# A change to a kernel

A Trainium2 kernel in raw Bass. Each change is traced through the code before it is run; then its result is given, and at the end why.

## The inputs

From the reference program:

~~~python
kernel_name = 'mk_adaln_d2_jaxref_r4_f5a8ec'
~~~

The reference program's inputs, by name, type and shape:

~~~text
L0_attn_x: float32 [1, 2048, 512]
L0_attn_Wq: float32 [512, 512]
L0_attn_bq: float32 [512]
L0_attn_Wk: float32 [512, 64]
L0_attn_bk: float32 [64]
L0_attn_Wv: float32 [512, 64]
L0_attn_bv: float32 [64]
L0_attn_Wo: float32 [512, 512]
L0_attn_bo: float32 [512]
L0_ffn_gate_weight: float32 [64, 512]
L0_ffn_gate_up_proj: float32 [64, 384, 512]
L0_ffn_down_proj: float32 [64, 512, 192]
L0_ffn_similarity: float32 [64, 64]
L0_c: float32 [1, 512]
L0_wmod: float32 [512, 3072]
L1_attn_Wq: float32 [512, 512]
L1_attn_bq: float32 [512]
L1_attn_Wkv: float32 [512, 256]
L1_attn_bkv: float32 [256]
L1_attn_Wo: float32 [512, 512]
L1_attn_bo: float32 [512]
L1_ffn_SU_ug: float32 [512]
L1_ffn_SU_dp: float32 [2048]
L1_ffn_Wscale_ug: float32 [4096]
L1_ffn_Wscale_dp: float32 [512]
L1_ffn_W_up: float32 [2048, 512]
L1_ffn_W_gate: float32 [2048, 512]
L1_ffn_W_down: float32 [512, 2048]
L1_c: float32 [1, 512]
L1_wmod: float32 [512, 3072]
~~~

## The kernel

This version passes the check below. Parts that the changes do not touch are left out, as marked.

~~~python
from contextlib import ExitStack
import concourse.bass as bass
from concourse import mybir
ALU = mybir.AluOpType
ACT = mybir.ActivationFunctionType
AX = mybir.AxisListType
F32 = mybir.dt.float32
BF16 = mybir.dt.bfloat16
I32 = mybir.dt.int32
U32 = mybir.dt.uint32
F16 = mybir.dt.float16
P = 128
S, C = 2048, 512
NT = S // P
KC = C // P
HD = 32
HP = P // HD
EPS = 1e-5
# ... lines 19 to 31 left out
RING = 4
NKV1 = 4
# ... lines 34 to 36 left out
INTER = 2048
FT = INTER // P
GT = 4
GN = GT * P
DVE_M, DVE_W = 12, 9
DVE_F = 21
ARENA = 24120
UPW, DOWNW = KC * 2 * FI, 2 * C
AHEAD = 3
KEPT = RING * (UPW + DOWNW)
# ... lines 47 to 52 stand in the diff
        self.eng, self.sem, self.base, self.k = eng, sem, 0, 0
    def did(self, ins):
        self.k += 1
        ins.then_inc(self.sem, 1)
    def settle(self):
        self.eng.wait_ge(self.sem, self.base + self.k)
    def loop(self, i, per):
        self.first, self.per = self.k, per
        self.base, self.k = i * per + self.first, 0
    def end(self, turns):
        assert self.k == self.per, ("steps a turn", self.k)
        self.base, self.k = 0, self.first + turns * self.per
def wait_tile(eng, sem, per, tile, k=None):
    if isinstance(tile, int) and tile < 0:
        return
    eng.wait_ge(sem, tile * per + (per if k is None else k))
def shift(tile, by):
    return tile + by
# ... lines 71 to 76 left out
def adaln_two_layers(nc, a, out):
    ctx = ExitStack()
    with ctx:
        def sb(name, shape, dt=F32):
            return ctx.enter_context(nc.sbuf_tensor(name, shape, dt))
        def sem(name):
            return ctx.enter_context(nc.semaphore(name))
        def dram(name, shape, dt=F32):
            return nc.dram_tensor(name, shape, dt).ap()
        def phase_semaphores(ph):
            mine = []
            ph.callback(nc.all_engine_barrier)
            ph.callback(nc.clear_and_free_semaphores, mine)
            def psem(name):
                mine.append(nc.alloc_semaphore(name=name))
                return mine[-1]
            return psem
        h_moe = dram("h_moe", [S + P, C + E])
        x_sum = [dram(f"x_sum{b}", [S + P, C]) for b in range(2)]
        x_res = sb("x_res", [P, NT, C])
        mod = sb("mod", [P, 2, 6, C])
        ident = sb("ident", [P, P])
# ... lines 99 to 102 left out
        neg_half = sb("neg_half", [P, 1])
        route = sb("route", [P, 8 * C])
        had = sb("had", [P, P])
        iota_row = sb("iota_row", [P, E])
        iota_col = sb("iota_col", [P, 1])
        slot_iota = sb("slot_iota", [P, SLOTS], F16)
        tok_f = sb("tok_f", [P, NT])
        down_scale = sb("down_scale", [P, C])
# ... lines 111 to 116 stand in the diff
        psum = [ctx.enter_context(nc.psum_tensor(f"bank{i}", [P, 512], F32)) for i in range(8)]
        class Carver:
# ... lines 119 to 131 left out
        NHEAD = C // HD
# ... lines 133 to 141 left out
        class Routed:
            def __init__(self):
# ... lines 144 to 153 left out
                pairs = lambda at: route[:, at:at + NT * E].rearrange("p (i n) -> p i n", n=P)
# ... lines 155 to 179 left out
        with ExitStack() as ph, nc.Block() as block:
            psem = phase_semaphores(ph)
# ... lines 182 to 191 left out
            c_in, consts_in, c_done, c_wide, mod_mm, mod_out, dve_steps, pool_steps = (
                psem(n) for n in
# ... lines 194 to 247 left out
        with ExitStack() as ph, nc.Block() as block:
            psem = phase_semaphores(ph)
# ... lines 250 to 257 left out
            h, hT = cv(C), cv(KC, P)
# ... lines 259 to 337 left out
                def turn(g, f, s, p, w, z):
                    if s is not None:
                        sp.wait_ge(kv_out, last_block(s) + 1)
                        sp.wait_ge(ready, 1)
                        if s >= 2:
                            sp.wait_ge(o_mm, 4 * (s - 1))
                        for win in range(2):
                            for at, blk, rows in pieces(s, win):
                                for to in (at, W0 + at):
                                    sp.dma_start(vw[to:to + rows.stop - rows.start, s % 2, win, :, 0:HD], vrow[rows, blk]).then_inc(vw_in[s % 2], 16)
                        sp.dma_start(x_sum[1][s * P:(s + 1) * P], zero[:, 0:C]).then_inc(filled, 16)
                        if s == 0:
                            for b in range(2):
                                sp.dma_start(x_sum[b][S:S + P], zero[:, 0:C]).then_inc(filled, 16)
                            sp.dma_start(h_moe[S:S + P], zero).then_inc(filled, 16)
                        if s >= NT - 2 - WMB and s < NT - 2:
                            sp.dma_start(routed.wm[:, s - (NT - 2 - WMB)], wmods[s - (NT - 2 - WMB)]).then_inc(wm_in, 16)
                    if z is not None:
                        sp.wait_ge(h2_done, z + 1)
                        sp.dma_start(h_moe[z * P:(z + 1) * P, 0:C], h2[:, z % 2]).then_inc(h2_stored[z % 2], 16)
                        sp.dma_start(x_sum[0][z * P:(z + 1) * P], x_res[:, z]).then_inc(x_kept, 16)
                    if f == NB - 1:
                        sp.wait_ge(xhat1, NB)
                        sp.dma_start(wd[:], a["ffn_down"]).then_inc(wd_in, 16)
# ... lines 362 to 375 left out
                def turn(g, f, s, p, w, z):
                    if z is not None:
                        b = z % 2
                        pool.wait_ge(xhat2, z + 1)
                        st.did(nc.gpsimd.tensor_tensor(h2[:, b], h2[:, b], mod[:, 0, 4], ALU.mult))
                        st.settle()
                        nc.gpsimd.tensor_tensor(h2[:, b], h2[:, b], mod[:, 0, 3], ALU.add).then_inc(h2_done, 1)
                    if w is not None:
                        pool.wait_ge(ready, 2)
                        pool.wait_ge(x_in, 16)
                        nc.gpsimd.tensor_tensor(x_res[:, w], x_res[:, w], bo, ALU.add).then_inc(x_pre, 1)
                    if g is not None:
                        pool.wait_ge(stats1, g + 1)
                        nc.gpsimd.tensor_tensor(r1[:, 1:2], st1[:, 7:8], neg_half[:], ALU.pow).then_inc(rstd1, 1)
                        pool.wait_ge(xhat1, g + 1)
                        st.did(nc.gpsimd.tensor_tensor(h, h, mod[:, 0, 1], ALU.mult))
                        st.settle()
                        nc.gpsimd.tensor_tensor(h, h, mod[:, 0, 0], ALU.add).then_inc(h_done, 1)
                    if w is not None:
                        pool.wait_ge(x_out, w + 1)
                        nc.gpsimd.tensor_tensor(r2[:, 1:2], st2[:, 7:8], neg_half[:], ALU.pow).then_inc(rstd2, 1)
                schedule(turn)
            @block.scalar
            def _(act):
                def exps(pair):
                    act.wait_ge(lg_shift, pair + 1)
                    two = lg[:, pair % 2]
# ... lines 403 to 540 left out
            def _(dve):
                st = Steps(dve, dve_steps)
                def absorb():
                    st.settle()
                    st.did(nc.vector.memset(spare[0:1], 0.0))
# ... lines 546 to 573 left out
                def shift_pair(pair):
                    two = lg[:, pair % 2]
# ... lines 576 to 579 left out
                def choose(pair):
                    two = lg[:, pair % 2]
# ... lines 582 to 690 left out
        with ExitStack() as ph, nc.Block() as block:
            psem = phase_semaphores(ph)
# ... lines 693 to 716 left out
            below = cv(2 * E)
# ... lines 718 to 971 left out
        with ExitStack() as ph, nc.Block() as block:
            psem = phase_semaphores(ph)
# ... lines 974 to 993 left out
            w_in = [psem(f"m_w_in{r}") for r in range(RING)]
# ... lines 995 to 1000 left out
                def tile(t):
                    return (t, t % 2, t // 2) if t >= 0 else None
# ... lines 1003 to 1053 left out
            def _(pool):
# ... lines 1055 to 1057 left out
                def turn(before, g, after):
                    if after is not None:
                        t, b, _ = after
                        wait_tile(pool, w_read, 1, shift(t, -2))
                        wait_tile(pool, xT_mm, 1, shift(t, -2))
                        pool.sem_inc(slots_known, 1)
                        slots = slot_rows[:, t:t + 1] if isinstance(t, int) and t < 2 else st_tok[:, b]
                        nc.gpsimd.indirect_dma_start(out=xg[:, b], out_offset=None, in_=h_moe,
                                                     in_offset=bass.IndirectOffsetOnAxis(ap=slots, axis=0)).then_inc(x_in[b], 16)
                    if before is not None:
                        t, b, _ = before
                        if not isinstance(t, int) or t >= 2:
                            wait_tile(pool, y_out, 1, shift(t, -2))
                            pool.sem_inc(rows_known, 1)
                            add_rows(b)
                used = schedule(pool, turn)
                pairs = (used + 1) // 2
# ... lines 1075 to 1124 left out
                def turn(before, g, after):
                    if before is not None:
                        t, b, _ = before
                        wait_tile(act, hT_mm, 1, t)
                        wait_tile(act, y_mm, 1, shift(t, -2), 2)
                        nc.scalar.copy(hiddenT[:, b], psum[4 + b][0:FH, 0:2 * P].rearrange("p (n q) -> p n q", n=2)).then_inc(hT_out, 1)
                    if g is not None:
                        t, b, _ = g
                        wait_tile(act, gu_mm, 1, t)
                        wait_tile(act, hidden_done, 1, shift(t, -2))
                        nc.scalar.activation(gate_act[:, b], psum[2 + b][:, 0:FI], ACT.Silu).then_inc(gate_done, 1)
                    if after is not None:
                        t, b, _ = after
                        wait_tile(act, xT_mm, 1, t)
                        wait_tile(act, gu_mm, 1, shift(t, -2))
                        nc.scalar.copy(xgT[:, b].rearrange("p k n -> p (k n)"), psum[b][:]).then_inc(xT_out, 1)
                schedule(act, turn)
            @block.vector
            def _(dve):
# ... lines 1144 to 1168 left out
                def butterfly(n, src, dst):
                    sv = src.rearrange("p (a two n) c -> p a two n c", two=2, n=n)
                    dv = dst.rearrange("p (a two n) c -> p a two n c", two=2, n=n)
# ... lines 1172 to 1184 left out
                def turn(before, g, after):
                    if after is not None:
                        e = dve.value_load(tile_expert[0:1, bass.ds(after[0], 1)], min_val=0, max_val=E - 1)
                    if g is not None:
                        t, b, _ = g
                        wait_tile(dve, gate_done, 1, t)
                        wait_tile(dve, hT_mm, 1, shift(t, -2))
                        wait_tile(dve, w_read, 1, t)
                        nc.vector.scalar_tensor_tensor(hidden[:, b], gate_act[:, b], row_w[:, b:b + 1], psum[2 + b][:, FI:2 * FI],
                                                       ALU.mult, ALU.mult).then_inc(hidden_done, 1)
                    if after is not None:
                        t, b, half = after
                        wait_tile(dve, x_in[b], 16, half)
                        wait_tile(dve, hidden_done, 1, shift(t, -2))
                        nc.vector.tensor_copy(st_tok[:, b], column(shift(t, 2)))
                        nc.vector.tensor_copy(row_w[:, b:b + 1], xg[:, b, bass.ds(e + C, 1)]).then_inc(w_read, 1)
                    if before is not None:
                        t, b, half = before
                        wait_tile(dve, y_mm, 1, t, 2)
                        wait_tile(dve, y_added[b], 16, shift(half, -1))
                        nc.vector.tensor_copy(st_dst[:, b], column(t))
                        nc.vector.tensor_tensor(y[:, b], psum[6 + b][:], mod[:, 0, 5], ALU.mult).then_inc(y_out, 1)
# ... lines 1207 to 1235 left out
        with ExitStack() as ph, nc.Block() as block:
            psem = phase_semaphores(ph)
# ... lines 1238 to 1256 left out
            assert cv.at <= TAIL, cv.at
            free = mod[:, 0].rearrange("p j c -> p (j c)")
            oT = free[:, 0:C].rearrange("p (r n) -> p r n", r=HP)
            rb = free[:, C:2 * C]
            hT = free[:, 2 * C:3 * C].rearrange("p (k n) -> p k n", k=KC)
# ... lines 1262 to 1267 stand in the diff
                     "kv_rows", "roped_q", "roped", "qT_mm", "q_in", "kx_done", "kT_mm", "k_in", "s_mm", "mx_done", "meta_sub",
                     "exp_done", "meta_exp", "r_done", "rb_out", "pT_mm", "pT_out", "pM_mm", "pM_out", "o_mm", "o_out", "wo_mm", "x_pre", "x_out",
                     "meta_mm", "v_meta_done", "dve_steps", "pool_steps")
            (ready, x_sums, stats, rstd, xhat, h_done, hT_mm, hT_out, q_mm, q_rows, kv_mm,
             kv_rows, roped_q, roped, qT_mm, q_in, kx_done, kT_mm, k_in, s_mm, mx_done, meta_sub,
             exp_done, meta_exp, r_done, rb_out, pT_mm, pT_out, pM_mm, pM_out, o_mm, o_out, wo_mm, x_pre, x_out,
             meta_mm, v_meta_done, dve_steps, pool_steps) = (psem("b_" + n) for n in names)
            x_in = [psem(f"b_x_in{b}") for b in range(XB)]
            rope_in = [psem(f"b_rope_in{b}") for b in range(2)]
# ... lines 1277 to 1284 stand in the diff
                return (0,) if t == 0 else (0, 1)
            def copies_before(t, c):
                return c if t == 0 else NKV1 + 2 * NKV1 * (t - 1) + 2 * c
# ... lines 1288 to 1290 left out
            def _(sp):
                def rows_in(t):
                    if t >= XB:
                        sp.wait_ge(x_sums, t - XB + 1)
                    sp.dma_start(x_res[:, t], x_sum[0][t * P:(t + 1) * P]).then_inc(x_in[t % XB], 16)
                    sp.dma_start(xb[:, t % XB], x_sum[1][t * P:(t + 1) * P]).then_inc(x_in[t % XB], 16)
# ... lines 1297 to 1303 stand in the diff
                        sp.dma_start(rope[:, y % 2], tables[y]).then_inc(rope_in[y % 2], 16)
# ... lines 1305 to 1312 stand in the diff
                mul = lambda out, x, y: nc.gpsimd.tensor_tensor(out, x, y, ALU.mult)
                def rotate(t, rows, at, n):
                    b = t % 2
                    x = qk[:, b, rows]
                    pairs = x.rearrange("p h (i two) -> p h i two", two=2)
# ... lines 1318 to 1323 left out
                    st.did(mul(x, x, rope[:, b, at].unsqueeze(1).to_broadcast([P, n, HD])))
                    st.settle()
                    return nc.gpsimd.tensor_tensor(x, x, rot[:, rows], ALU.add)
# ... lines 1327 to 1333 stand in the diff
                    if y is not None:
                        pool.wait_ge(stats, y + 1)
                        if y:
                            pool.wait_ge(xhat, y)
                        nc.gpsimd.tensor_tensor(r1[:, 1:2], st1[:, 7:8], neg_half[:], ALU.pow).then_inc(rstd, 1)
                    if p is not None:
                        pool.wait_ge(rope_in[p % 2], 16 * (p // 2 + 1))
                        pool.wait_ge(q_rows, p + 1)
# ... lines 1342 to 1347 stand in the diff
                        st.settle()
                        nc.gpsimd.tensor_tensor(h, h, mod[:, 1, 0], ALU.add).then_inc(h_done, 1)
# ... lines 1350 to 1355 stand in the diff
                copy = nc.scalar.copy
                def exps(t, c):
                    if t >= 2 and c == 0:
                        act.wait_ge(r_done, t - 1)
                    for r in range(HP):
                        n = HP * c + r
                        act.wait_ge(mx_done, NHEAD * t + n + 1)
# ... lines 1363 to 1365 left out
                def copy_pT(t, c):
                    if t and c == 0:
                        act.wait_ge(o_mm, 2 * NKV1 * t)
# ... lines 1369 to 1375 stand in the diff
                            act.wait_ge(o_out, w)
                        copy(rb, b_r[:]).then_inc(rb_out, 1)
                    if p is not None:
                        act.wait_ge(hT_mm, p + 1)
                        if p:
                            act.wait_ge(kv_mm, p)
                        copy(hT.rearrange("p k n -> p (k n)"), bb[:]).then_inc(hT_out, 1)
                    if f is not None:
                        act.wait_ge(qT_mm, f + 1)
                        if f >= 2:
                            act.wait_ge(s_mm, NHEAD * (f - 1))
                        copy(qT[:, f % 2].rearrange("p c n -> p (c n)"), ba[:]).then_inc(q_in, 1)
# ... lines 1388 to 1393 stand in the diff
                                copy(rT, bb[0:NHEAD, 2 * P:3 * P]).then_inc(pM_out, 1)
                                copy(metaT.rearrange("p b n -> p (b n)"), bb[:, 0:2 * P]).then_inc(pM_out, 1)
                            if f is not None:
                                act.wait_ge(kT_mm, f + 1)
                                act.wait_ge(ready, 1)
                                if s is not None:
                                    act.wait_ge(s_mm, NHEAD * (s + 1))
# ... lines 1401 to 1404 left out
                                copy(kT[:, :, at:at + P], fresh).then_inc(k_in, 1)
                        if s is not None:
                            exps(s, c)
                    if s is not None:
                        act.wait_ge(meta_sub, NKV1 * (s + 1))
# ... lines 1410 to 1413 left out
            def _(pe):
                def scores(t, c):
# ... lines 1416 to 1418 left out
                    pe.wait_ge(mx_done, NHEAD * t + HP * c)
# ... lines 1420 to 1422 left out
                def turn_probs(t, c):
                    pe.wait_ge(exp_done, NHEAD * t + HP * c + HP)
# ... lines 1425 to 1427 left out
                    for k in chunks(t):
                        for r in range(HP):
# ... lines 1430 to 1436 stand in the diff
                        pe.wait_ge(h_done, p + 1)
                        if p:
# ... lines 1439 to 1443 left out
                        mm.then_inc(hT_mm, 1)
                    if f is not None:
# ... lines 1446 to 1448 left out
                        for c in range(NKV1):
                            mm = nc.tensor.transpose(ba[:, c * P:(c + 1) * P], qk[:, f % 2, HP * c:HP * c + HP].rearrange("p h d -> p (h d)"), ident[:])
                        mm.then_inc(qT_mm, 1)
# ... lines 1452 to 1457 stand in the diff
                        turn_probs(a, 0)
                    if p is not None:
                        pe.wait_ge(hT_out, p + 1)
# ... lines 1461 to 1467 left out
                    if p is not None:
# ... lines 1469 to 1471 left out
                        mm.then_inc(kv_mm, 1)
# ... lines 1473 to 1486 left out
                    if a is not None:
# ... lines 1488 to 1494 left out
                        nc.tensor.transpose(bb[0:NHEAD, 2 * P:3 * P], rinv, ident[:]).then_inc(pM_mm, 1)
                    if f is not None:
                        pe.wait_ge(kx_done, f + 1)
                        pe.wait_ge(q_in, f + 1)
                        if w is not None:
                            pe.wait_ge(x_out, w + 1)
# ... lines 1501 to 1520 left out
            def _(dve):
                st = Steps(dve, dve_steps)
                def absorb():
                    st.settle()
                    st.did(nc.vector.memset(spare[:, 1:2], 0.0))
# ... lines 1526 to 1533 left out
                def maxima(t, c):
# ... lines 1535 to 1538 left out
                    if t >= 2 and c == 0:
                        dve.wait_ge(exp_done, NHEAD * (t - 1))
                        dve.wait_ge(pM_mm, t - 1)
                    for r in range(HP):
                        n = HP * c + r
                        dve.wait_ge(s_mm, NHEAD * t + n + 1)
                        nc.vector.tensor_tensor_reduce(slot(t, c)[:, r], psum[r][:, 0:KEYS1], mask1[:, kind], -1.0, 3e38, ALU.add, ALU.min,
                                                       accum_out=nmx[:, t % 2, n:n + 1]).then_inc(mx_done, 1)
                    dve.wait_ge(mx_done, NHEAD * t + HP * c + HP)
                    heads = slice(HP * c, HP * c + HP)
                    nc.vector.tensor_tensor(prob_meta[:, t % 2, heads], nmx[:, t % 2, heads].unsqueeze(2).to_broadcast([P, HP, META]),
                                            slot(t, c)[:, :, 0:META], ALU.subtract).then_inc(meta_sub, 1)
                def sums(t):
                    dve.wait_ge(meta_exp, t + 1)
                    dve.wait_ge(exp_done, NHEAD * t + NHEAD)
# ... lines 1554 to 1560 left out
                def join_rows(t):
                    dve.wait_ge(x_in[t % XB], 32 * (t // XB + 1))
                    nc.vector.tensor_tensor(x_res[:, t], x_res[:, t], xb[:, t % XB], ALU.add).then_inc(x_sums, 1)
                def statistics(t):
                    dve.wait_ge(x_sums, t + 1)
                    if t:
                        dve.wait_ge(xhat, t)
                    absorb()
                    st.did(nc.vector.bn_stats(st1[:, 0:6], x_res[:, t]))
                    absorb()
# ... lines 1571 to 1577 stand in the diff
                            dve.wait_ge(wo_mm, w)
                        dve.wait_ge(rb_out, w + 1)
                        nc.vector.tensor_tensor(oT.rearrange("p r n -> p (r n)"), b_o[:], rb, ALU.mult).then_inc(o_out, 1)
# ... lines 1581 to 1584 left out
                    if f is not None:
# ... lines 1586 to 1588 left out
                        nc.vector.tensor_copy(kx[:], qk[:, f % 2, NHEAD:].unsqueeze(2).to_broadcast([P, NKV1, HP, HD])).then_inc(kx_done, 1)
# ... lines 1590 to 1592 left out
                    if p is not None:
                        dve.wait_ge(q_mm, p + 1)
                        if p >= 2:
# ... lines 1596 to 1601 stand in the diff
                        maxima(s, 1)
                    if y is not None:
                        dve.wait_ge(rstd, y + 1)
                        dve.wait_ge(stats, y + 1)
# ... lines 1606 to 1611 stand in the diff
                            dve.wait_ge(o_mm, 2 * NKV1 * (p - VRING + 2))
                        st.did(nc.vector.tensor_tensor(qk[:, p % 2, NHEAD:].rearrange("p h d -> p (h d)"), bb[:, 0:NKV1 * HD], bqk_row[:, C:], ALU.add))
                        st.settle()
                        nc.vector.tensor_tensor(v[:, p % VRING].rearrange("p h d -> p (h d)"), bb[:, NKV1 * HD:2 * NKV1 * HD], bv_row, ALU.add).then_inc(kv_rows, 1)
                    if s is not None:
                        maxima(s, 2)
                    if w is not None:
# ... lines 1619 to 1624 stand in the diff
                dve.wait_ge(x_out, NT)
        with ExitStack() as ph, nc.Block() as block:
            psem = phase_semaphores(ph)
            NG = NT // GT
            FR = mybir.dt.float32r
            scoped.close()
            def fr(name, *shape):
# ... lines 1632 to 1658 stand in the diff
                with eng.Fori(1, NG - 1) as g:
                    if steps:
                        steps.loop(g - 1, per)
                    group(g, False)
                if steps:
                    steps.end(NG - 2)
                group(NG - 1, True)
                finish()
            def tile_at(f):
                return (f - 1) // 3 if f % 3 == 1 and 0 < f < 3 * GT else None
# ... lines 1669 to 1680 stand in the diff
                        if last and f >= FT - RING:
                            break
                        nxt = (f + RING) % FT
                        sp.wait_ge(w_lo_done, g * FT + f + 1)
                        sp.dma_start(raw[:, nxt % RING], a["ffn_up"][nxt]).then_inc(w_in[nxt % RING], 16)
                schedule(sp, lambda: None, group, lambda: None)
            @block.gpsimd
            def _(pool):
                st = Steps(pool, pool_steps)
                def norm(t, b):
                    wait_tile(pool, stats, 1, t)
                    nc.gpsimd.tensor_tensor(r1[:, b:b + 1], st1[:, 7:8], neg_half[:], ALU.pow).then_inc(rstd, 1)
                    wait_tile(pool, xhat, 1, t)
                    st.did(nc.gpsimd.tensor_tensor(h[:, b], h[:, b], mod[:, 1, 4], ALU.mult))
                    st.settle()
# ... lines 1696 to 1706 stand in the diff
                    passes = [(x, y) for (x_h, x_l), (y_h, y_l) in pairs for x, y in ((x_h, y_h), (x_h, y_l), (x_l, y_h))]
                    for n, (x, y) in enumerate(passes):
                        mm = nc.tensor.matmul(bank, x, y, start=(n == 0), stop=(n == len(passes) - 1))
# ... lines 1710 to 1728 stand in the diff
                    n, b = g * FT + f, f % 2
                    wait_tile(pe, in_lo_done, 1, n)
                    if f == 0:
                        wait_tile(pe, y_out, GT, shift(g, -1))
# ... lines 1733 to 1740 left out
                def group(g, last):
                    wait_tile(pe, x_lo_done, KC, g)
                    for f in range(FT):
                        n, b = g * FT + f, f % 2
                        wait_tile(pe, w_lo_done, 1, n)
                        wait_tile(pe, gate_done, 1, shift(n, -1))
                        pair = lambda k, half: ((w_hi[:, b, k, half], w_lo[:, b, k, half]), (x_hi[:, k], x_lo[:, k]))
                        product(gate_bank[:], [pair(k, 0) for k in range(KC)]).then_inc(gate_mm, 1)
                        wait_tile(pe, inner_done, 1, shift(n, -1))
# ... lines 1750 to 1763 left out
                schedule(pe, prepare, group, lambda: down(NG - 1, FT - 1))
            @block.scalar
# ... lines 1766 to 1778 stand in the diff
                    wait_tile(act, up_mm, 1, shift(n, -2))
                    nc.scalar.copy(w_hi[:, f % 2], raw[:, f % RING]).then_inc(w_hi_done, 1)
                def store(g, i):
                    t = g * GT + i
                    wait_tile(act, y_out, 1, t)
                    dst = out_rows[t] if isinstance(t, int) else out_rows[bass.ds(t, 1)].rearrange("o p c -> (o p) c")
# ... lines 1785 to 1792 stand in the diff
                def group(g, last):
                    for f in range(FT):
                        n, b = g * FT + f, f % 2
                        if f < FT - 1:
# ... lines 1797 to 1800 left out
                        wait_tile(act, inner_done, 1, shift(n, -2))
                        nc.scalar.activation(gate_act[:, b], gate_bank[:], ACT.Silu, scale=scales[:, 0, f:f + 1]).then_inc(gate_done, 1)
                        if first(g):
                            nc.scalar.copy(wd_hi[:, f], wd[:, f]).then_inc(wd_hi_done, 1)
                        wait_tile(act, inner_done, 1, n)
                        wait_tile(act, down_mm, 1, shift(n, -2))
                        nc.scalar.copy(in_hi[:, b], inner).then_inc(in_hi_done, 1)
# ... lines 1808 to 1823 left out
            def _(dve):
                st = Steps(dve, dve_steps)
                sub = lambda out, x, y: nc.vector.tensor_tensor(out, x, y, ALU.subtract)
                def absorb():
# ... lines 1828 to 1834 stand in the diff
                    st.did(nc.vector.bn_aggr(st1[:, 6:8], st1[:, 0:6]))
# ... lines 1836 to 1848 stand in the diff
                        st.did(nc.vector.tensor_tensor(dv[:, x, 0], sv[:, x, 0], sv[:, x, 1], ALU.add))
                        st.did(nc.vector.tensor_tensor(dv[:, x, 1], sv[:, x, 0], sv[:, x, 1], ALU.subtract))
                    st.settle()
                    sv, dv = pairs(mixT, 2), pairs(hT, 2)
                    st.did(nc.vector.tensor_tensor(dv[:, 0, 0], sv[:, 0, 0], sv[:, 0, 1], ALU.add))
                    st.settle()
# ... lines 1855 to 1861 stand in the diff
                    sub(w_lo[:, b], raw[:, f % RING], w_hi[:, b].bitcast(F32)).then_inc(w_lo_done, 1)
                def outputs(g):
                    for i in range(GT):
                        t = g * GT + i
                        wait_tile(dve, down_mm, FT, g)
# ... lines 1867 to 1882 stand in the diff
                    for f in range(FT):
                        n, b = g * FT + f, f % 2
                        if f < FT - 1:
# ... lines 1886 to 1893 left out
                        wait_tile(dve, in_lo_done, 1, shift(n, -1))
                        nc.vector.scalar_tensor_tensor(inner, up_bank[:], scales[:, 1, f:f + 1], gate_act[:, b],
                                                       ALU.mult, ALU.mult).then_inc(inner_done, 1)
                        if first(g):
                            wait_tile(dve, wd_hi_done, 1, f)
                            sub(wd_lo[:, f], wd[:, f], wd_hi[:, f].bitcast(F32)).then_inc(wd_lo_done, 1)
                        wait_tile(dve, in_hi_done, 1, n)
                        sub(in_lo[:, b], inner, in_hi[:, b].bitcast(F32)).then_inc(in_lo_done, 1)
# ... lines 1902 to 1916 left out
def constants():
    import numpy as np
    r = np.arange(P)
    had = np.ones((1, 1), np.float32)
    while had.shape[0] < P:
        had = np.block([[had, had], [had, -had]]).astype(np.float32)
    squares = np.stack([np.eye(P), (r[:, None] < r[None, :]), had]).astype(np.float32)
    at = HOP * (r[:, None] // W0)
# ... lines 1925 to 1969 left out
~~~

## The check

Each version is built for the chip and then run in the instruction-level simulator with its race detector on. The run must end, and the outputs must be finite and agree with the reference within bounds. A version can fail by a data race, a semaphore race, a deadlock, NaN or inf, wrong values, a read of memory that it has not written, or a refusal by the build. The simulator fills memory that was never written with NaN and refuses most reads of bytes that still belong to an earlier tile.

## Change 1, to the kernel above

~~~diff
--- before.py
+++ after.py
@@ -47,6 +47,8 @@
 SCRATCH0 = KEPT + NT * E + E + 2 * C
 TAIL = 16820
 TEND = TAIL + NT * E + 2 * E + 2
+RAW = KC * 2 * P
+EARLY = 3
 WMB = 3
 class Steps:
     def __init__(self, eng, sem):
@@ -111,6 +113,7 @@
         slot_rows = sb("slot_rows", [P, SLOTS + 4], I32)
         tile_expert = sb("tile_expert", [1, SLOTS + 2], I32)
         expert_end = sb("expert_end", [1, E], I32)
+        ffn_scales = sb("ffn_scales", [P, 3, FT])
         scoped = ctx.enter_context(ExitStack())
         wd = scoped.enter_context(nc.sbuf_tensor("wd", [P, FT, C], F32))
         arena = scoped.enter_context(nc.sbuf_tensor("arena", [P, ARENA], F32))
@@ -1262,6 +1265,13 @@
             rot = free[:, 3 * C:3 * C + NQK * HD].rearrange("p (h d) -> p h d", h=NQK)
             prob_meta = free[:, 5 * C:6 * C].rearrange("p (b h k) -> p b h k", b=2, h=NHEAD)
             h = down_scale[:]
+            assert EARLY * RAW <= KC * C + KC * 2 * NKV1 * HD
+            hz = route[:, KC * GN:].rearrange("p (i c) -> p i c", i=GT)
+            hzT = route[:, 0:KC * GN].rearrange("p (k n) -> p k n", k=KC)
+            z_st, z_r = cv(GT, 8), cv(GT)
+            assert cv.at <= TAIL, cv.at
+            (z_stats, z_rstd, z_xhat, z_done, zT_mm, zT_out, z_in) = (
+                psem("b_" + n) for n in ("z_stats", "z_rstd", "z_xhat", "z_done", "zT_mm", "zT_out", "z_in"))
             XB, ROWS_AHEAD = 8, 4
             xb = route[:].rearrange("p (b c) -> p b c", b=XB)
             names = ("ready", "x_sums", "stats", "rstd", "xhat", "h_done", "hT_mm", "hT_out", "q_mm", "q_rows", "kv_mm",
@@ -1277,8 +1287,9 @@
             ba, bb, b_o, b_r = psum[6], psum[7], psum[4], psum[5]
             def schedule(turn):
                 tile = lambda t: t if 0 <= t < NT else None
+                first_rows = {NT - 3: (0, 1), NT - 2: (2, 3)}
                 for m in range(-3, NT + 2):
-                    turn(y=tile(m + 3), p=tile(m + 2), f=tile(m + 1), s=tile(m), a=tile(m - 1), w=tile(m - 2))
+                    turn(y=tile(m + 3), p=tile(m + 2), f=tile(m + 1), s=tile(m), a=tile(m - 1), w=tile(m - 2), z=first_rows.get(m, ()))
             def slot(t, c):
                 return prob[:, (HP * t + c) % GROUPS]
             def chunks(t):
@@ -1297,7 +1308,7 @@
                 for t in range(ROWS_AHEAD):
                     rows_in(t)
                 tables = a["rope"].rearrange("(t p) k d -> t p k d", p=P)
-                def turn(y, p, f, s, a, w):
+                def turn(y, p, f, s, a, w, z):
                     if y is not None:
                         if y >= 2:
                             sp.wait_ge(roped, y - 1)
@@ -1305,8 +1316,15 @@
                         if y + ROWS_AHEAD < NT:
                             rows_in(y + ROWS_AHEAD)
                 schedule(turn)
+                sp.dma_start(ffn_scales[:, 0:2], a["ug_cols"]).then_inc(z_in, 16)
+                sp.dma_start(ffn_scales[:, 2], a["su_dp_cols"]).then_inc(z_in, 16)
+                sp.wait_ge(kv_mm, NT)
+                for r in range(EARLY):
+                    at = TAIL + r * RAW
+                    sp.dma_start(arena[:, at:at + RAW].rearrange("p (k h n) -> p k h n", k=KC, h=2), a["ffn_up"][r]).then_inc(z_in, 16)
                 for b in range(2):
                     sp.wait_ge(rope_in[b], 16 * NT // 2)
+                sp.wait_ge(z_in, 16 * (2 + EARLY))
             @block.gpsimd
             def _(pool):
                 st = Steps(pool, pool_steps)
@@ -1327,7 +1345,7 @@
                 st.did(nc.gpsimd.memset(kT[:], 0.0))
                 st.settle()
                 pool.sem_inc(ready, 1)
-                def turn(y, p, f, s, a, w):
+                def turn(y, p, f, s, a, w, z):
                     if w is not None:
                         pool.wait_ge(xhat, w + 1)
                         nc.gpsimd.tensor_tensor(x_res[:, w], x_res[:, w], bo, ALU.add).then_inc(x_pre, 1)
@@ -1342,6 +1360,9 @@
                         if p:
                             pool.wait_ge(roped, p)
                         rotate(p, slice(0, NHEAD), 0, NHEAD).then_inc(roped_q, 1)
+                    for i in z:
+                        pool.wait_ge(z_stats, i + 1)
+                        nc.gpsimd.tensor_tensor(z_r[:, i:i + 1], z_st[:, i, 7:8], neg_half[:], ALU.pow).then_inc(z_rstd, 1)
                     if y is not None:
                         pool.wait_ge(xhat, y + 1)
                         st.did(mul(h, h, mod[:, 1, 1]))
@@ -1350,6 +1371,11 @@
                     if p is not None:
                         pool.wait_ge(kv_rows, p + 1)
                         rotate(p, slice(NHEAD, NQK), 2, NKV1).then_inc(roped, 1)
+                    for i in z:
+                        pool.wait_ge(z_xhat, i + 1)
+                        st.did(mul(hz[:, i], hz[:, i], mod[:, 1, 4]))
+                        st.settle()
+                        nc.gpsimd.tensor_tensor(hz[:, i], hz[:, i], mod[:, 1, 3], ALU.add).then_inc(z_done, 1)
                 schedule(turn)
             @block.scalar
             def _(act):
@@ -1369,7 +1395,7 @@
                     for n, k in enumerate(chunks(t)):
                         act.wait_ge(pT_mm, copies_before(t, c) + n + 1)
                         copy(probT[:, k, c].rearrange("p r n -> p (r n)"), psum[4 + k][:]).then_inc(pT_out, 1)
-                def turn(y, p, f, s, a, w):
+                def turn(y, p, f, s, a, w, z):
                     if w is not None:
                         act.wait_ge(o_mm, 2 * NKV1 * w + HP)
                         if w:
@@ -1388,6 +1414,9 @@
                     for c in range(NKV1):
                         if a is not None:
                             copy_pT(a, c)
+                        if a == NT - 1:
+                            act.wait_ge(zT_mm, c + 1)
+                            copy(hzT[:, :, c * P:(c + 1) * P], psum[c][:].rearrange("p (k n) -> p k n", k=KC)).then_inc(zT_out, 1)
                         if c == NKV1 - 1:
                             if a is not None:
                                 act.wait_ge(pM_mm, a + 1)
@@ -1430,7 +1459,7 @@
                             at = META + P * k
                             mm = nc.tensor.transpose(psum[4 + k][:, r * P:(r + 1) * P], slot(t, c)[:, r, at:at + P], ident[:])
                         mm.then_inc(pT_mm, 1)
-                def turn(y, p, f, s, a, w):
+                def turn(y, p, f, s, a, w, z):
                     if s is not None:
                         scores(s, 0)
                     if p is not None:
@@ -1452,6 +1481,13 @@
                     if f == 0:
                         pe.wait_ge(kv_rows, 1)
                         nc.tensor.matmul(b_r[:, 0:NKV1 * HD], spread, v[0:META, 0].rearrange("p h d -> p (h d)"), start=True, stop=True).then_inc(meta_mm, 1)
+                    if a == NT - 1:
+                        pe.wait_ge(mx_done, NHEAD * NT)
+                        for i in range(GT):
+                            pe.wait_ge(z_done, i + 1)
+                            for k in range(KC):
+                                mm = nc.tensor.transpose(psum[i][:, k * P:(k + 1) * P], hz[:, i, k * P:(k + 1) * P], ident[:])
+                            mm.then_inc(zT_mm, 1)
                     if a is not None:
                         if a == 0:
                             pe.wait_ge(v_meta_done, 1)
@@ -1571,7 +1607,33 @@
                     st.did(nc.vector.bn_aggr(st1[:, 6:8], st1[:, 0:6]))
                     st.settle()
                     nc.vector.tensor_scalar(st1[:, 7:8], st1[:, 7:8], EPS, None, ALU.add).then_inc(stats, 1)
-                def turn(y, p, f, s, a, w):
+                def z_statistics(i):
+                    dve.wait_ge(x_out, i + 1)
+                    absorb()
+                    st.did(nc.vector.bn_stats(z_st[:, i, 0:6], x_res[:, i]))
+                    absorb()
+                    st.did(nc.vector.bn_aggr(z_st[:, i, 6:8], z_st[:, i, 0:6]))
+                    st.settle()
+                    nc.vector.tensor_scalar(z_st[:, i, 7:8], z_st[:, i, 7:8], EPS, None, ALU.add).then_inc(z_stats, 1)
+                def z_rows(i):
+                    dve.wait_ge(z_rstd, i + 1)
+                    dve.wait_ge(z_stats, i + 1)
+                    dve.wait_ge(x_sums, NT)
+                    nc.vector.tensor_scalar(hz[:, i], x_res[:, i], z_st[:, i, 6:7], z_r[:, i:i + 1], ALU.subtract, ALU.mult).then_inc(z_xhat, 1)
+                def mix():
+                    dve.wait_ge(zT_out, GT)
+                    hzM = hz.rearrange("p i c -> p (i c)").rearrange("p (k n) -> p k n", k=KC)
+                    pairs = lambda x, n: x.rearrange("p (x two n) c -> p x two n c", two=2, n=n)
+                    sv, dv = pairs(hzT, 1), pairs(hzM, 1)
+                    for x in range(KC // 2):
+                        st.did(nc.vector.tensor_tensor(dv[:, x, 0], sv[:, x, 0], sv[:, x, 1], ALU.add))
+                        st.did(nc.vector.tensor_tensor(dv[:, x, 1], sv[:, x, 0], sv[:, x, 1], ALU.subtract))
+                    st.settle()
+                    sv, dv = pairs(hzM, 2), pairs(hzT, 2)
+                    st.did(nc.vector.tensor_tensor(dv[:, 0, 0], sv[:, 0, 0], sv[:, 0, 1], ALU.add))
+                    st.did(nc.vector.tensor_tensor(dv[:, 0, 1], sv[:, 0, 0], sv[:, 0, 1], ALU.subtract))
+                    st.settle()
+                def turn(y, p, f, s, a, w, z):
                     if w is not None:
                         dve.wait_ge(o_mm, 2 * NKV1 * (w + 1))
                         if w:
@@ -1596,6 +1658,8 @@
                             dve.wait_ge(qT_mm, p - 1)
                             dve.wait_ge(kx_done, p - 1)
                         nc.vector.tensor_tensor(qk[:, p % 2, 0:NHEAD].rearrange("p h d -> p (h d)"), bb[:], bqk_row[:, 0:C], ALU.add).then_inc(q_rows, 1)
+                    for i in z:
+                        z_statistics(i)
                     if a is not None:
                         sums(a)
                     if s is not None:
@@ -1606,6 +1670,8 @@
                         if y:
                             dve.wait_ge(hT_mm, y)
                         nc.vector.tensor_scalar(h, x_res[:, y], st1[:, 6:7], r1[:, 1:2], ALU.subtract, ALU.mult).then_inc(xhat, 1)
+                    for i in z:
+                        z_rows(i)
                     if p is not None:
                         dve.wait_ge(kv_mm, p + 1)
                         if p >= VRING - 1:
@@ -1619,6 +1685,8 @@
                         dve.wait_ge(wo_mm, w + 1)
                         dve.wait_ge(x_pre, w + 1)
                         nc.vector.tensor_tensor(x_res[:, w], ba[:], x_res[:, w], ALU.add).then_inc(x_out, 1)
+                    if a == NT - 1:
+                        mix()
                     if s is not None:
                         maxima(s, 3)
                 schedule(turn)
@@ -1632,27 +1700,31 @@
                 return ph.enter_context(nc.sbuf_tensor(name, [P, *shape], FR))[:]
             wd_lo, wd_hi = fr("wd_lo", FT, C), fr("wd_hi", FT, C)
             w_hi, w_lo = fr("w_hi", 2, KC, 2, P), fr("w_lo", 2, KC, 2, P)
-            x_hi, x_lo = fr("x_hi", KC, GN), fr("x_lo", KC, GN)
             in_hi, in_lo = fr("in_hi", 2, GN), fr("in_lo", 2, GN)
-            arena = ph.enter_context(nc.sbuf_tensor("ffn_arena", [P, RING * KC * 2 * P + GN + 64], F32))
+            x_hi = fr("x_hi", KC, GN)
+            below = FT * C + 2 * RAW * 2 + 2 * GN * 2 + KC * GN
+            ph.enter_context(nc.sbuf_tensor("ffn_gap", [P, TAIL - below], F32))
+            arena = ph.enter_context(nc.sbuf_tensor("ffn_arena", [P, RING * RAW + GN + 64], F32))
+            x_lo = fr("x_lo", KC, GN)
             cv = Carver()
             raw = cv(RING, KC, 2, P)
             inner = cv(GN)
-            scales, su_dp = cv(2, FT), cv(FT)
+            scales, su_dp = ffn_scales[:, 0:2], ffn_scales[:, 2]
             st1, r1 = cv(8), cv(2)
             spare = cv(1)
             old_mod, old_hot = mod[:, 0], route[:]
             h, y, gate_act = old_mod[:, 0:2], old_mod[:, 2:4], old_mod[:, 4:6]
             hT, mixT = (old_hot[:, n * KC * GN:(n + 1) * KC * GN].rearrange("p (k n) -> p k n", k=KC) for n in range(2))
-            names = ("scale_in", "stats", "rstd", "xhat", "h_done", "hT_mm", "hT_out", "mixed", "xT_mm", "x_hi_done",
+            names = ("stats", "rstd", "xhat", "h_done", "hT_mm", "hT_out", "mixed", "xT_mm", "x_hi_done",
                      "x_lo_done", "w_hi_done", "w_lo_done", "gate_mm", "up_mm", "gate_done", "inner_done", "in_hi_done",
                      "in_lo_done", "wd_hi_done", "wd_lo_done", "down_mm", "y_out", "scaled", "dve_steps", "pool_steps")
-            (scale_in, stats, rstd, xhat, h_done, hT_mm, hT_out, mixed, xT_mm, x_hi_done,
+            (stats, rstd, xhat, h_done, hT_mm, hT_out, mixed, xT_mm, x_hi_done,
              x_lo_done, w_hi_done, w_lo_done, gate_mm, up_mm, gate_done, inner_done, in_hi_done,
              in_lo_done, wd_hi_done, wd_lo_done, down_mm, y_out, scaled, dve_steps, pool_steps) = (psem("f_" + n) for n in names)
             w_in = [psem(f"f_w_in{r}") for r in range(RING)]
             y_stored = [psem(f"f_y_stored{b}") for b in range(2)]
             gate_bank, up_bank = psum[4], psum[5]
+            x_bank = lambda g, k: psum[k] if first(g) else psum[6 + k % 2]
             def schedule(eng, prepare, group, finish, steps=None, per=0):
                 prepare()
                 group(0, False)
@@ -1669,12 +1741,12 @@
             def first(g):
                 return isinstance(g, int) and g == 0
             def landed(eng, g, f):
-                eng.wait_ge(w_in[f % RING], g * (16 * FT // RING) + 16 * (f // RING + 1))
+                early = 1 if f % RING < EARLY else 0
+                if not first(g) or f // RING + 1 > early:
+                    eng.wait_ge(w_in[f % RING], g * (16 * FT // RING) + 16 * (f // RING + 1 - early))
             @block.sync
             def _(sp):
-                sp.dma_start(scales[:], a["ug_cols"]).then_inc(scale_in, 16)
-                sp.dma_start(su_dp, a["su_dp_cols"]).then_inc(scale_in, 16)
-                for r in range(RING):
+                for r in range(EARLY, RING):
                     sp.dma_start(raw[:, r], a["ffn_up"][r]).then_inc(w_in[r], 16)
                 def group(g, last):
                     for f in range(FT):
@@ -1696,11 +1768,11 @@
                     nc.gpsimd.tensor_tensor(h[:, b], h[:, b], mod[:, 1, 3], ALU.add).then_inc(h_done, 1)
                 norm(0, 0)
                 norm(1, 1)
-                with pool.Fori(0, NT // 2 - 1) as i:
+                with pool.Fori(0, (NT - GT) // 2 - 1) as i:
                     st.loop(i, 2)
                     norm(i * 2 + 2, 0)
                     norm(i * 2 + 3, 1)
-                st.end(NT // 2 - 1)
+                st.end((NT - GT) // 2 - 1)
             @block.tensor
             def _(pe):
                 def product(bank, pairs):
@@ -1710,19 +1782,17 @@
                     return mm
                 def transposes(t, i):
                     b = i % 2
-                    wait_tile(pe, h_done, 1, t)
-                    wait_tile(pe, hT_out, 1, shift(t, -2))
+                    wait_tile(pe, h_done, 1, shift(t, -GT))
+                    wait_tile(pe, hT_out, 1, shift(t, -GT - 2))
                     for k in range(KC):
                         mm = nc.tensor.transpose(psum[6 + b][:, k * P:(k + 1) * P], h[:, b, k * P:(k + 1) * P], ident[:])
                     mm.then_inc(hT_mm, 1)
                 def transform(g, k):
-                    wait_tile(pe, mixed, 1, g)
-                    if k >= 2:
+                    wait_tile(pe, mixed, 1, shift(g, -1))
+                    if k >= 2 and not first(g):
                         wait_tile(pe, x_lo_done, KC, g, k - 1)
-                    nc.tensor.matmul(psum[6 + k % 2][:], had[:], hT[:, k], start=True, stop=True).then_inc(xT_mm, 1)
+                    nc.tensor.matmul(x_bank(g, k)[:], had[:], hT[:, k], start=True, stop=True).then_inc(xT_mm, 1)
                 def prepare():
-                    for i in range(GT):
-                        transposes(i, i)
                     for k in range(KC):
                         transform(0, k)
                 def down(g, f):
@@ -1766,13 +1836,13 @@
             def _(act):
                 out_rows = out[0].rearrange("(t p) c -> t p c", p=P)
                 def copy_hT(t, i):
-                    wait_tile(act, hT_mm, 1, t)
+                    wait_tile(act, hT_mm, 1, shift(t, -GT))
                     if i == 0:
                         wait_tile(act, xT_mm, 1, shift(t, -1))
                     nc.scalar.copy(hT[:, :, i * P:(i + 1) * P], psum[6 + i % 2][:].rearrange("p (k n) -> p k n", k=KC)).then_inc(hT_out, 1)
                 def split_x(g, k):
                     wait_tile(act, xT_mm, KC, g, k + 1)
-                    nc.scalar.copy(x_hi[:, k], psum[6 + k % 2][:]).then_inc(x_hi_done, 1)
+                    nc.scalar.copy(x_hi[:, k], x_bank(g, k)[:]).then_inc(x_hi_done, 1)
                 def split_w(g, f):
                     n = g * FT + f
                     landed(act, g, f)
@@ -1785,8 +1855,6 @@
                     act.dma_start(dst, y[:, i % 2]).then_inc(y_stored[i % 2], 16)
                 def prepare():
                     split_w(0, 0)
-                    for i in range(GT):
-                        copy_hT(i, i)
                     for k in range(KC):
                         split_x(0, k)
                     act.wait_ge(scaled, 1)
@@ -1828,7 +1896,7 @@
                     st.settle()
                     st.did(nc.vector.memset(spare[:], 0.0))
                 def stats_of(t):
-                    wait_tile(dve, xhat, 1, shift(t, -1))
+                    wait_tile(dve, xhat, 1, shift(t, -GT - 1))
                     absorb()
                     st.did(nc.vector.bn_stats(st1[:, 0:6], tile_of(x_res, t)))
                     absorb()
@@ -1836,13 +1904,13 @@
                     st.settle()
                     nc.vector.tensor_scalar(st1[:, 7:8], st1[:, 7:8], EPS, None, ALU.add).then_inc(stats, 1)
                 def xhat_of(t, b):
-                    wait_tile(dve, rstd, 1, t)
-                    wait_tile(dve, stats, 1, t)
-                    wait_tile(dve, hT_mm, 1, shift(t, -2))
+                    wait_tile(dve, rstd, 1, shift(t, -GT))
+                    wait_tile(dve, stats, 1, shift(t, -GT))
+                    wait_tile(dve, hT_mm, 1, shift(t, -GT - 2))
                     nc.vector.tensor_scalar(h[:, b], tile_of(x_res, t), st1[:, 6:7], r1[:, b:b + 1],
                                             ALU.subtract, ALU.mult).then_inc(xhat, 1)
                 def mix(g):
-                    wait_tile(dve, hT_out, GT, g)
+                    wait_tile(dve, hT_out, GT, shift(g, -1))
                     pairs = lambda x, n: x.rearrange("p (x two n) c -> p x two n c", two=2, n=n)
                     sv, dv = pairs(hT, 1), pairs(mixT, 1)
                     for x in range(KC // 2):
@@ -1855,7 +1923,7 @@
                     nc.vector.tensor_tensor(dv[:, 0, 1], sv[:, 0, 0], sv[:, 0, 1], ALU.subtract).then_inc(mixed, 1)
                 def rest_x(g, k):
                     wait_tile(dve, x_hi_done, KC, g, k + 1)
-                    sub(x_lo[:, k], psum[6 + k % 2][:], x_hi[:, k].bitcast(F32)).then_inc(x_lo_done, 1)
+                    sub(x_lo[:, k], x_bank(g, k)[:], x_hi[:, k].bitcast(F32)).then_inc(x_lo_done, 1)
                 def rest_w(g, f):
                     n, b = g * FT + f, f % 2
                     wait_tile(dve, w_hi_done, 1, n)
@@ -1867,16 +1935,11 @@
                         wait_tile(dve, y_stored[i % 2], 16, shift(g * (GT // 2) + i // 2, -1))
                         nc.vector.tensor_tensor(y[:, i % 2], psum[i][:], tile_of(x_res, t), ALU.add).then_inc(y_out, 1)
                 def prepare():
-                    dve.wait_ge(scale_in, 32)
                     st.did(nc.vector.tensor_scalar(scales[:], scales[:], float(C) ** -0.5, None, ALU.mult))
                     st.settle()
                     nc.vector.tensor_tensor(scales[:, 1], scales[:, 1], su_dp, ALU.mult).then_inc(scaled, 1)
                     dve.wait_ge(scaled, 1)
                     rest_w(0, 0)
-                    for t in range(GT):
-                        stats_of(t)
-                        xhat_of(t, t % 2)
-                    mix(0)
                     for k in range(KC):
                         rest_x(0, k)
                 def group(g, last):
~~~

### Trace

1. Hunks in order.
- Constants RAW = 4\*2\*128 = 1024 and EARLY = 3.
- `ffn_scales` [P,3,16].
- Second attention phase: `hz` = route 2048..4095, `hzT` = route 0..2047, `z_st`, `z_r`, seven semaphores, and a `z` argument giving (0,1) at m=13 and (2,3) at m=14.
- SP: two scale loads, plus three `ffn_up` loads at arena TAIL.
- Pool: pow and modulation on `hz`.
- ACT: copies banks 0..3 into `hzT`.
- PE: transposes `hz` into banks 0..3.
- DVE: statistics, rows, `mix`.
- FFN phase: new allocation order with `ffn_gap`, `scale_in` gone, `x_bank`, `landed`, shorter pool loop, and counts shifted by GT.

2. Does `hz` overwrite live data? `xb` has eight slots of C over all of route, and `hz` covers slots 4..7. `z_rows` has `dve.wait_ge(x_sums, NT)`. A join waits for `x_in` at 32 per use and increments `x_sums`, so at 16 every load has landed and been read. The last `y` is 15 at m=12 and `z` begins at m=13, so that wait does not depend on later work. Slots 0..3 (`hzT`) are written by ACT after `zT_mm`, which follows `z_done`, `z_xhat` and that same wait. Ordered.

3. Do DVE and Pool cross at m=13? The tiles are p=15, f=14, s=13, a=12, w=11. DVE issues q_rows(15), z_statistics(0), z_statistics(1), sums(12), maxima(13,1), z_rows(0), z_rows(1), kv_rows(15). Pool issues x_pre(11), rotate q(15), pow(0), pow(1), the rotation of keys after kv_rows 16, then mul and add for 0 and 1. `z_rows` needs `z_rstd`, whose pow comes before Pool's kv_rows wait. That is the order that avoids a cycle. At m=14 there is no `p`, so the chain is shorter.

4. Same-engine reads in `z_statistics`. `absorb()` settles the previous step before bn_aggr, and `st.settle()` precedes the in-place EPS add. `z_rows` waits `z_stats` and `z_rstd`. It reads `x_res[:, i]` after `x_out` i+1 was awaited, and w=11 means tiles 0..3 finished long before. Pool uses `st.did` and `st.settle` between mul and add. Modulation rows 4 and 3 of `mod[:, 1]` are the ones the FFN `norm` uses, and `free` is `mod[:, 0]` only.

5. Banks at a=15 (m=16). PE waits `mx_done` NHEAD\*NT, so every score bank 0..3 has been read; maxima(15,3) was issued at m=15. Then it waits `z_done` 1..4 and transposes four blocks per bank. ACT at c waits `zT_mm` c+1 and reads bank c, so PE may be on another bank but never on the same one. turn_probs uses banks 4 and 5. After copy_pT(15,0) ACT waits on transposes that PE placed before turn_probs(15,0), so PE is already past them.

6. Could `mix` hang DVE? It waits `zT_out` 4, which follows copy_pT(15,3). The DVE pieces that this may need, o_out(14) and sums(15), stand earlier in the same turn, and x_out(14) is also before `mix`. Part of PE's turn is left out, but nothing printed asks DVE for later work. `mix` overwrites `hz` as `hzM` after `zT_out` 4, so the transposes are complete. It writes `hzT` in its second half and settles. The FFN's `hT` is the n=0 half of route, the same 2048 columns in the same k,n order.

7. Early loads. SP waits `kv_mm` NT, then writes arena 16820..19891. The assertion gives 3072 <= 2048+1024, exactly the size of the q weights plus the k/v weights. Their placement is in lines left out. If they start at TAIL, the last kv matmul follows every q matmul, and the Trainium skill's TensorE page says matmuls complete in program order. SP waits `z_in` 80 = 16\*5, the sum of all five loads, before the block ends. A full total is the only value used, so sharing one semaphore is harmless.

8. Does `ffn_arena` land at TAIL? `scoped` held wd (8192 words) and then arena. The new order is wd_lo 8192, wd_hi 8192, w_hi+w_lo 4096, in_hi+in_lo 2048, x_hi 2048, gap. After wd_lo that is 8192+4096+2048+2048 = 16384 = `below`. The gap is 16820-16384 = 436, so with exact stacking the start is arena+16820. The gap is 1744 bytes, a multiple of 16 but not of 32. If the raw allocator rounded each tensor to 32 bytes, raw would lie four words late and the first three weight tiles would be shifted. No printed line shows such rounding or its absence. wd is still read after `scoped.close()` in place of wd_lo, so exact stacking is already relied on, but with sizes that are multiples of 32 bytes. This stays open.

9. Space. The new FFN set is 31296+436 = 31732 words, below the 32312 released. `ffn_scales` adds 192 bytes for good. The full total cannot be formed, since several allocations are left out.

10. `landed`. g=0: f=0,1,2 have 1 > 1 false and skip; f=3 waits 16; f=4 waits 16, the first increment of ring 0. g=1, f=0: 64+0, and ring 0 received nxt 4, 8, 12, 0 = 64. g=1, f=3: 80, with the initial 16. Correct in a middle group and in the last. The skipped waits rest on the phase end after SP's `z_in` wait.

11. FFN counters. The pool loop has 5 turns, so tiles 2..11, 12 = NT-GT. t=4: `h_done` 1, `hT_out` skipped, `stats` 1. t=6: `hT_out` 1, `hT_mm` 1. copy_hT for t=4 keeps `xT_mm` >= 4, the four transforms of group 0. mix(1) waits `hT_out` 4, transform(1,k) waits `mixed` 1. t=15: `h_done` 12, the last count.

12. `x_bank` in group 0 uses banks 0..3, which `down` later fills. PE's group starts with `x_lo_done` 4, so DVE has read them. Groups from 1 on use 6 and 7 with the k>=2 wait kept. Skipping that wait for g=0 is right, as each k has its own bank. transposes(4) into bank 6 meets no reader in this phase.

13. The `scale_in` wait is gone along with its loads, now covered by `z_in`. `scales[:]` and `su_dp` are slices of `ffn_scales` with the earlier shapes [P,2,16] and [P,16].

14. Weighing. No printed wait, bank or count fails. The riskiest access is ACT's unwaited read of `raw[:, 0]`, closed in time by `sp.wait_ge(z_in, 16 * (2 + EARLY))` and in place by the `TAIL - below` gap. What remains is allocator rounding, which would give wrong values, and the unseen contents of TAIL. The forecast is a pass.

Verdict before the run: it passes the check (chance of passing: 69 in 100).

### Result

The version read memory that it had not written, or went out of bounds.

~~~text
RuntimeError: Attempt to read data for sbuf tensor ffn_arena (id: 35) accessed memory that's potentially conflicting with
  - arena (line 119, 
~~~

## Why change 1 failed

Another version passed the same check. Against the failing version:

~~~diff
--- before.py
+++ after.py
@@ -40,12 +40,12 @@
 GN = GT * P
 DVE_M, DVE_W = 12, 9
 DVE_F = 21
-ARENA = 24120
+ARENA = 24128
 UPW, DOWNW = KC * 2 * FI, 2 * C
 AHEAD = 3
 KEPT = RING * (UPW + DOWNW)
 SCRATCH0 = KEPT + NT * E + E + 2 * C
-TAIL = 16820
+TAIL = 16824
 TEND = TAIL + NT * E + 2 * E + 2
 RAW = KC * 2 * P
 EARLY = 3
@@ -1704,6 +1704,7 @@
             x_hi = fr("x_hi", KC, GN)
             below = FT * C + 2 * RAW * 2 + 2 * GN * 2 + KC * GN
             ph.enter_context(nc.sbuf_tensor("ffn_gap", [P, TAIL - below], F32))
+            raw_early = [arena[:, at:at + RAW].rearrange("p (k h n) -> p k h n", k=KC, h=2) for at in range(TAIL, TAIL + EARLY * RAW, RAW)]
             arena = ph.enter_context(nc.sbuf_tensor("ffn_arena", [P, RING * RAW + GN + 64], F32))
             x_lo = fr("x_lo", KC, GN)
             cv = Carver()
@@ -1740,6 +1741,8 @@
                 return (f - 1) // 3 if f % 3 == 1 and 0 < f < 3 * GT else None
             def first(g):
                 return isinstance(g, int) and g == 0
+            def raw_of(g, f):
+                return raw_early[f] if first(g) and f < EARLY else raw[:, f % RING]
             def landed(eng, g, f):
                 early = 1 if f % RING < EARLY else 0
                 if not first(g) or f // RING + 1 > early:
@@ -1847,7 +1850,7 @@
                     n = g * FT + f
                     landed(act, g, f)
                     wait_tile(act, up_mm, 1, shift(n, -2))
-                    nc.scalar.copy(w_hi[:, f % 2], raw[:, f % RING]).then_inc(w_hi_done, 1)
+                    nc.scalar.copy(w_hi[:, f % 2], raw_of(g, f)).then_inc(w_hi_done, 1)
                 def store(g, i):
                     t = g * GT + i
                     wait_tile(act, y_out, 1, t)
@@ -1927,7 +1930,7 @@
                 def rest_w(g, f):
                     n, b = g * FT + f, f % 2
                     wait_tile(dve, w_hi_done, 1, n)
-                    sub(w_lo[:, b], raw[:, f % RING], w_hi[:, b].bitcast(F32)).then_inc(w_lo_done, 1)
+                    sub(w_lo[:, b], raw_of(g, f), w_hi[:, b].bitcast(F32)).then_inc(w_lo_done, 1)
                 def outputs(g):
                     for i in range(GT):
                         t = g * GT + i
~~~

SP loads the first three weight tiles in the attention phase through the old tensor: `sp.dma_start(arena[:, at:at + RAW]...` with `at = TAIL + r * RAW`. The next phase runs `scoped.close()`, allocates `ffn_arena`, and carves `raw` from it. Before the first reads of those three slots nothing writes them through the new name, since the loop is now `for r in range(EARLY, RING)` and each refill waits for `w_lo_done`. The first read is likely ACT's `split_w(0, 0)`, which copies `raw[:, f % RING]`. Those bytes still belong to `arena`, and the message names exactly that pair: a read for `ffn_arena` conflicting with `arena`. The rule is in the check's text and in the message: equal addresses do not carry ownership to a new name.

The repair builds `raw_early` while `arena` still names the old tensor. `raw_of` then sends both group 0 readers, the copy and `sub`, through it. This cures the naming fault.

The other edit makes `TAIL` 16824, so the gap grows from 436 words (1744 bytes, not a multiple of 32) to 440 (1760 bytes, a multiple). The message does not show whether rounding had displaced `raw`. Not run on a chip: with exact stacking the bytes are the right ones, ordered by the `z_in` wait and the barrier, and only the checker objects. With rounding, a chip would read shifted weights.

The trace in hindsight. Step 8 went wrong. It asked only whether the address matches, "Does `ffn_arena` land at TAIL?", and step 14 repeated it: the read of `raw[:, 0]` is closed "in place by the `TAIL - below` gap". It was assumed that a read through a new tensor may pick up what an old one left. The check refuses "bytes that still belong to an earlier tile", and the diff shows a write under `arena` followed by a read under `ffn_arena`.

The same step touched the clue. In the passing kernel `wd` also outlives `scoped.close()`, but it is read under its own name in `sub(wd_lo[:, f], wd[:, f], ...)`, and `raw` was filled through its own name by `sp.dma_start(raw[:, r], ...)`. Steps 7 and 10 counted the `z_in` total and the `landed` skips correctly, yet order says nothing of ownership.

The rounding doubt in step 8 was left open fairly; the passing version's gap is a multiple of 32 bytes, so that doubt does not arise there.

To carry over. When a load is moved ahead of a phase boundary and its bytes are read through a tensor allocated later, check under which tensor each byte was written as well as the address and the order. This checker refuses most reads of such bytes through the new name until those bytes are written under that name.
